# A change to a kernel

A Trainium2 kernel in Tile for eight cores. Each change is traced through the code before it is run; then its result is given, and at the end why.

## The inputs

From the reference program:

~~~python
kernel_name = 'mk_conv_preact_d2_conv_nchw128_fa776f'
_drawn_inputs = setup_float32
def setup_float32(seed: int = 0):
    np.random.seed(seed)
    _w = jnp.asarray
    def _rec_inputs():
        import jax
        import jax.numpy as jnp
        _gk = jax.random.key(0)
        x = -0.0003929 + 0.9999 * jax.random.normal(jax.random.fold_in(_gk, 1), (8, 128, 128, 128), jnp.float32)
        return x
    x = _rec_inputs()
    def _L0_conv_setup():
        import jax, jax.numpy as jnp
        import numpy as np
        HEADS = 4
        DIM_HEAD = 32
        DIM = 128
        HIDDEN = HEADS * DIM_HEAD
        key = jax.random.key(0)
        k1, k2, k3, k4 = jax.random.split(key, 4)
        B, C, H, W = (8, DIM, 128, 128)
        x = jax.random.normal(k1, (B, C, H, W), dtype=jnp.float32)
        w_qkv = jax.random.normal(k2, (3 * HIDDEN, DIM), dtype=jnp.float32) * (1.0 / np.sqrt(DIM))
        w_out = jax.random.normal(k3, (DIM, HIDDEN), dtype=jnp.float32) * (1.0 / np.sqrt(HIDDEN))
        b_out = jax.random.normal(k4, (DIM,), dtype=jnp.float32) * 0.01
        return {'x': x, 'w_qkv': w_qkv, 'w_out': w_out, 'b_out': b_out}
    _L0_conv_all = _L0_conv_setup()
    _L0_conv_in = {k: v for k, v in _L0_conv_all.items() if k in ('w_qkv', 'w_out', 'b_out', )}
    del _L0_conv_all
    def _L1_conv_setup():
        import jax, jax.numpy as jnp
        import numpy as np
        K = 3
        OUT = 128
        PAD = K // 2
        key = jax.random.key(0)
        k1, k2 = jax.random.split(key)
        x = jax.random.normal(k1, (32, 128, 56, 56), dtype=jnp.float32)
        weight = jax.random.normal(k2, (K * K * OUT, 128), dtype=jnp.float32) * 0.05
        return {'x': x, 'weight': weight}
    _L1_conv_all = _L1_conv_setup()
    _L1_conv_in = {k: v for k, v in _L1_conv_all.items() if k in ('weight', )}
    del _L1_conv_all
    return {
        "x": x,
        "L0_conv_w_qkv": _L0_conv_in["w_qkv"],
        "L0_conv_w_out": _L0_conv_in["w_out"],
        "L0_conv_b_out": _L0_conv_in["b_out"],
        "L1_conv_weight": _L1_conv_in["weight"],
    }
def setup_float32(seed=0):
    import zlib
    import numpy as np
    out = dict(_drawn_inputs(seed))
    spreads = {}
    factors = {'L0_conv_b_out': 6.295}
    for name, (base, spread) in spreads.items():
        noise = np.random.default_rng([zlib.crc32(name.encode()), seed]).standard_normal(out[name].shape)
        drawn = base * np.exp(spread * noise) if base else spread * noise
        out[name] = jnp.asarray(drawn.astype(out[name].dtype))
    for name, factor in factors.items():
        out[name] = (out[name] * factor).astype(out[name].dtype)
    return out
def setup_inputs():
    return {k: jnp.asarray(v).astype(jnp.bfloat16) for k, v in setup_float32(0).items()}
~~~

## The kernel

This version passes the check below. Lines that stand in the diff are not repeated here, as marked.

~~~python
# ... lines 1 to 22 stand in the diff
        a = ArmIdentity(k, n=128)
        if a.logical == want:
            return a
    raise AssertionError("no such core")
def kernel(tc, ins, outs):
    nc = tc.nc
    out = outs[0]
    x_in = ins["x"]
    wqkv, wout = ins["L0_conv_w_qkv"], ins["L0_conv_w_out"]
    bout, wconv = ins["L0_conv_b_out"], ins["L1_conv_weight"]
    eye = np.eye(128, dtype=np.float32)
# ... lines 34 to 284 stand in the diff
~~~

## The check

Each version is built for the chip and then run in the instruction-level simulator with its race detector on. The run must end, and the outputs must be finite and agree with the reference within bounds. A version can fail by a data race, a semaphore race, a deadlock, NaN or inf, wrong values, a read of memory that it has not written, or a refusal by the build. The simulator fills memory that was never written with NaN and refuses most reads of bytes that still belong to an earlier tile. Tile gives a tile its slot at its first write; tiles of one tag take their slots in the order in which the code first writes them, while other ready work may be reordered; a deadlock over slots is found when the kernel is built.

## Change 1, to the kernel above

~~~diff
--- before.py
+++ after.py
@@ -1,22 +1,27 @@
 import numpy as np
 import concourse.bass as bass
 import concourse.tile as tile
+from contextlib import ExitStack
 from concourse import mybir
-from concourse.libnrt import PhysicalAddress
+from concourse.libnrt import ArmIdentity
 from concourse.kernels.custom_comms.operand import get_peer_info
 F32 = mybir.dt.float32
 BF = mybir.dt.bfloat16
 ALU = mybir.AluOpType
 ACTF = mybir.ActivationFunctionType
 ENG = mybir.EngineType
+G = 4
+NR = G
+R = 128 // G
+PX = R * 128
+CR = 8
+NC = R // CR
+CPX = CR * 128
+NSLOT = 5
 HW = 16384
-NBLK = 128
-CH = 2048
-NCH = HW // CH
 def input_shard_spec():
-    return {"x": (("core_a", "core_b", "hbm"), None, None, None)}
+    return {}
 def _core_of_rank(arm, r):
-    from concourse.libnrt import ArmIdentity
     want = arm.logical - arm.logical % 8 + r
     base = int(arm) - int(arm) % 8
     for k in range(base, base + 8):
@@ -34,251 +39,386 @@
     ga = np.kron(np.eye(32, dtype=np.float32), np.full((4, 4), 0.25, np.float32))
     msk = np.kron(np.eye(4, dtype=np.float32), np.ones((32, 32), np.float32))
     consts = nc.inline_tensor(np.concatenate([eye, ga, msk], 1), name="consts_k")
-    pid_stage = nc.dram_tensor("stage_out", [8, 128, HW], BF)
-    from contextlib import ExitStack
+    edge = np.ones((8, 128, 4), np.float32)
+    for r in range(8):
+        edge[r, :, 0] = 0.0 if r % G == 0 else 1.0
+        edge[r, :, 1] = 0.0 if r % G == G - 1 else 1.0
+    edge[:, :, 2:4] = 1.0 - edge[:, :, 0:2]
+    edges = nc.inline_tensor(edge, name="edges_k")
+    pid = nc.partition_id()
+    h = pid % G
+    grp = pid // G
     es = ExitStack()
     with es:
         cst = es.enter_context(tc.sbuf_pool(name="cst", bufs=1))
         big = es.enter_context(tc.sbuf_pool(name="big", bufs=1))
-        sm = es.enter_context(tc.sbuf_pool(name="sm", bufs=1))
-        x = big.tile([128, HW], BF, name="x")
-        for j in range(NCH):
-            nc.sync.dma_start(out=x[:, j * CH:(j + 1) * CH],
-                              in_=x_in[0, :, j * 16:(j + 1) * 16, :].rearrange("c h w -> c (h w)"))
+        sm = es.enter_context(tc.sbuf_pool(name="sm", bufs=2))
+        ps = es.enter_context(tc.psum_pool(name="ps", bufs=1))
+        xs = []
+        for k in range(NR):
+            xk = big.tile([128, R + 2, 128], BF, name=f"x{k}")
+            xs.append(xk)
+        def load_x(k, parts):
+            n = R // parts
+            for j in range(parts):
+                nc.sync.dma_start(out=xs[k][:, 1 + j * n:1 + (j + 1) * n, :],
+                                  in_=x_in[bass.ds(grp * NR + k, 1), :, bass.ds(h * R + j * n, n), :].rearrange("b c h w -> c (b h) w"))
+        load_x(0, 4)
         ct = cst.tile([128, 384], F32, name="ct")
         nc.scalar.dma_start(out=ct[:], in_=consts[:, :])
         wq_l = cst.tile([128, 3, 128], BF, name="wq_l")
         nc.scalar.dma_start(out=wq_l[:], in_=wqkv[:, :].rearrange("(t d) c -> d t c", t=3))
+        ed = cst.tile([128, 4], F32, name="ed")
+        nc.scalar.dma_start(out=ed[:], in_=edges[bass.ds(pid, 1), :, :].rearrange("a p f -> p (a f)"))
+        load_x(1, 1)
         wo_l = cst.tile([128, 128], BF, name="wo_l")
         nc.scalar.dma_start(out=wo_l[:], in_=wout[:, :])
         bo = cst.tile([128, 1], BF, name="bo")
         nc.scalar.dma_start(out=bo[:], in_=bout[:].rearrange("(c o) -> c o", o=1))
         wc_l = cst.tile([128, 9, 128], BF, name="wc_l")
         nc.scalar.dma_start(out=wc_l[:], in_=wconv[:, :].rearrange("(t o) i -> o t i", t=9))
+        for k in range(2, NR):
+            load_x(k, 1)
+        for k in range(NR):
+            for (row, dst, mk) in (((h * R + 127) % 128, 0, 0), ((h * R + R) % 128, R + 1, 1)):
+                nc.sync.dma_start(out=xs[k][:, dst, :],
+                                  in_=x_in[bass.ds(grp * NR + k, 1), :, bass.ds(row, 1), :].rearrange("b c h w -> c (b h w)"))
         eyef, gaf, mskf = ct[:, 0:128], ct[:, 128:256], ct[:, 256:384]
         eyeb = cst.tile([128, 128], BF, name="eyeb")
         nc.vector.tensor_copy(out=eyeb[:], in_=eyef)
         onesf = cst.tile([128, 128], F32, name="onesf")
         nc.vector.memset(onesf[:], 1.0)
-        bof = cst.tile([128, 1], F32, name="bof")
-        nc.vector.tensor_copy(out=bof[:], in_=bo[:])
+        xTs = []
+        for i in range(2):
+            xt = big.tile([128, R, 130], BF, name=f"xT{i}")
+            nc.vector.memset(xt[:, :, 128:130], 1.0)
+            xTs.append(xt)
+        xTs = [xTs[k % 2] for k in range(NR)]
         wkT = cst.tile([128, 128], BF, name="wkT")
         wvT = cst.tile([128, 128], BF, name="wvT")
         woT = cst.tile([128, 128], BF, name="woT")
         wcT = cst.tile([128, 9, 128], BF, name="wcT")
-        xT = big.tile([128, NBLK, 130], BF, name="xT")
-        nc.gpsimd.memset(xT[:, :, 128:130], 1.0)
-        with tc.psum_pool(name="ps1", bufs=1) as ps1:
-            wt_ps = ps1.tile([128, 6, 128], BF, name="wt_ps", tag="tp", bufs=3)
+        ws = cst.tile([128, 9, 128], BF, name="ws")
+        bof = cst.tile([128, 1], F32, name="bof")
+        ex1 = [big.tile([128, G, 130], F32, name=f"exa{k}") for k in range(NR)]
+        ex2 = [big.tile([128, G, 130], F32, name=f"exb{k}") for k in range(NR)]
+        land = [big.tile([128, 7, CPX], BF, name=f"land{s}") for s in range(NSLOT)]
+        NSTEP = NR * NC
+        def weights_early():
+            wt_ps = ps.tile([128, 8, 128], BF, name="wt_ps", tag="wk", bufs=3)
             nc.tensor.transpose(wt_ps[:, 0], wq_l[:, 1], eyeb[:])
+            nc.vector.tensor_copy(out=wkT[:], in_=wt_ps[:, 0])
+        def weights_mid():
+            wt_ps = ps.tile([128, 8, 128], BF, name="wt_ps2", tag="wk", bufs=3)
             nc.tensor.transpose(wt_ps[:, 1], wq_l[:, 2], eyeb[:])
             nc.tensor.transpose(wt_ps[:, 2], wo_l[:], eyeb[:])
-            nc.vector.tensor_copy(out=wkT[:], in_=wt_ps[:, 0])
             nc.vector.tensor_copy(out=wvT[:], in_=wt_ps[:, 1])
             nc.vector.tensor_copy(out=woT[:], in_=wt_ps[:, 2])
-            gram = ps1.tile([128, 512], F32, name="gram")
-            for g in range(NBLK // 8):
-                tp = ps1.tile([128, 8, 128], BF, name="tp", tag="tp", bufs=3)
+            nc.vector.tensor_copy(out=bof[:], in_=bo[:])
+        def weights_late():
+            for q in range(3):
+                ctp = ps.tile([128, 8, 128], BF, name="ctp", tag="wk", bufs=3)
+                for t in range(3):
+                    nc.tensor.transpose(ctp[:, t], wc_l[:, q * 3 + t], eyeb[:])
+                nc.vector.tensor_copy(out=wcT[:, q * 3:(q + 1) * 3], in_=ctp[:, 0:3])
+            wr = cst.tile([128, 3, 3, 128], F32, name="wr")
+            wv4 = wcT[:].rearrange("p (a b) o -> p a b o", a=3)
+            for (ry, a0, a1) in ((0, 1, 2), (1, 0, 1), (2, 0, 1)):
+                nc.gpsimd.tensor_add(out=wr[:, ry], in0=wv4[:, a0], in1=wv4[:, a1])
+                if ry == 1:
+                    nc.gpsimd.tensor_add(out=wr[:, ry], in0=wr[:, ry], in1=wv4[:, 2])
+            ws4 = ws[:].rearrange("p (a b) o -> p a b o", a=3)
+            wtmp = cst.tile([128, 3, 128], F32, name="wtmp")
+            nc.gpsimd.tensor_add(out=ws4[:, :, 0], in0=wr[:, :, 1], in1=wr[:, :, 2])
+            nc.gpsimd.tensor_add(out=wtmp[:], in0=wr[:, :, 0], in1=wr[:, :, 1])
+            nc.gpsimd.tensor_copy(out=ws4[:, :, 2], in_=wtmp[:])
+            nc.gpsimd.tensor_add(out=ws4[:, :, 1], in0=wtmp[:], in1=wr[:, :, 2])
+        st = [dict() for _ in range(NR)]
+        def stage1(k):
+            gram = ps.tile([128, 512], F32, name="gram", tag="acc", bufs=2)
+            x, xT = xs[k], xTs[k]
+            for g in range(R // 8):
+                tp = ps.tile([128, 8, 128], BF, name="tp", tag="wk", bufs=3)
                 for b in range(8):
-                    blk = g * 8 + b
-                    nc.tensor.transpose(tp[:, b], x[:, blk * 128:(blk + 1) * 128], eyeb[:])
-                if g % 3 == 2:
+                    nc.tensor.transpose(tp[:, b], x[:, 1 + g * 8 + b, :], eyeb[:])
+                if g % 2 == 1:
                     nc.scalar.copy(out=xT[:, g * 8:(g + 1) * 8, 0:128], in_=tp[:])
                 else:
                     nc.vector.tensor_copy(out=xT[:, g * 8:(g + 1) * 8, 0:128], in_=tp[:])
                 for b in range(8):
                     blk = g * 8 + b
                     nc.tensor.matmul(gram[:, 0:129], lhsT=xT[:, blk, 0:128], rhs=xT[:, blk, 0:129],
-                                     start=(blk == 0), stop=(blk == NBLK - 1))
+                                     start=(blk == 0), stop=(blk == R - 1))
+            nc.vector.tensor_copy(out=ex1[k][:, 0, 0:129], in_=gram[:, 0:129])
+        def stats(k):
+            s = st[k]
+            gt = sm.tile([128, 129], F32, name="gt")
+            nc.vector.tensor_reduce(out=gt[:], in_=ex1[k][:, :, 0:129].rearrange("p g f -> p f g"),
+                                    axis=mybir.AxisListType.X, op=ALU.add)
             mE = sm.tile([128, 2], F32, name="mE")
-            nc.vector.tensor_scalar(out=mE[:, 0:1], in0=gram[:, 128:129], scalar1=1.0 / HW, scalar2=None, op0=ALU.mult)
+            nc.vector.tensor_scalar(out=mE[:, 0:1], in0=gt[:, 128:129], scalar1=1.0 / HW, scalar2=None, op0=ALU.mult)
             junk = sm.tile([128, 128], F32, name="junk")
-            nc.vector.tensor_tensor_reduce(out=junk[:], in0=gram[:, 0:128], in1=eyef, scale=1.0 / HW, scalar=0.0,
+            nc.vector.tensor_tensor_reduce(out=junk[:], in0=gt[:, 0:128], in1=eyef, scale=1.0 / HW, scalar=0.0,
                                            op0=ALU.mult, op1=ALU.add, accum_out=mE[:, 1:2])
-            g1p = ps1.tile([128, 512], F32, name="g1p", tag="misc", bufs=2)
+            g1p = ps.tile([128, 512], F32, name="g1p", tag="ms", bufs=1)
             nc.tensor.matmul(g1p[:, 0:2], lhsT=gaf, rhs=mE[:], start=True, stop=True)
             g1 = sm.tile([128, 2], F32, name="g1")
             nc.vector.tensor_copy(out=g1[:], in_=g1p[:, 0:2])
-            r1 = sm.tile([128, 1], F32, name="r1")
             gsq = sm.tile([128, 1], F32, name="gsq")
             nc.vector.tensor_mul(out=gsq[:], in0=g1[:, 0:1], in1=g1[:, 0:1])
-            nc.vector.scalar_tensor_tensor(out=r1[:], in0=g1[:, 1:2], scalar=1e-5, in1=gsq[:], op0=ALU.add, op1=ALU.subtract)
-            nc.scalar.activation(out=r1[:], in_=r1[:], func=ACTF.Sqrt)
-            nc.vector.reciprocal(out=r1[:], in_=r1[:])
+            ve = sm.tile([128, 1], F32, name="ve")
+            nc.vector.scalar_tensor_tensor(out=ve[:], in0=g1[:, 1:2], scalar=1e-5, in1=gsq[:], op0=ALU.add, op1=ALU.subtract)
+            ln = sm.tile([128, 1], F32, name="ln")
+            nc.scalar.activation(out=ln[:], in_=ve[:], func=ACTF.Ln)
+            r1 = sm.tile([128, 1], F32, name="r1")
+            nc.scalar.activation(out=r1[:], in_=ln[:], func=ACTF.Exp, scale=-0.5)
             wkTs = sm.tile([128, 128], BF, name="wkTs")
             nc.vector.tensor_scalar(out=wkTs[:], in0=wkT[:], scalar1=r1[:], scalar2=None, op0=ALU.mult)
+            s.update(gt=gt, mE=mE, g1=g1, r1=r1, wkTs=wkTs)
+        def stats_late(k):
+            s = st[k]
+            mE, g1, r1, gt = s["mE"], s["g1"], s["r1"], s["gt"]
             dg = sm.tile([128, 3, 128], F32, name="dg")
             nc.vector.tensor_scalar(out=dg[:, 0], in0=eyef, scalar1=mE[:, 0:1], scalar2=None, op0=ALU.mult)
             nc.vector.tensor_scalar(out=dg[:, 1], in0=eyef, scalar1=g1[:, 0:1], scalar2=None, op0=ALU.mult)
             nc.vector.tensor_scalar(out=dg[:, 2], in0=eyef, scalar1=r1[:], scalar2=None, op0=ALU.mult)
-            bcp = ps1.tile([128, 512], F32, name="bcp", tag="misc", bufs=2)
+            bcp = ps.tile([128, 512], F32, name="bcp", tag="ms", bufs=1)
             nc.tensor.matmul(bcp[:, 0:384], lhsT=onesf[:], rhs=dg[:].rearrange("p a b -> p (a b)"), start=True, stop=True)
             g1bc = sm.tile([128, 128], F32, name="g1bc")
-            nc.vector.tensor_copy(out=g1bc[:], in_=bcp[:, 128:256])
+            nc.scalar.copy(out=g1bc[:], in_=bcp[:, 128:256])
             wqs = sm.tile([128, 128], BF, name="wqs")
             nc.vector.tensor_tensor(out=wqs[:], in0=wq_l[:, 0], in1=bcp[:, 256:384], op=ALU.mult)
             covx = sm.tile([128, 130], F32, name="covx")
-            nc.vector.tensor_scalar(out=junk[:], in0=bcp[:, 0:128], scalar1=mE[:, 0:1], scalar2=None, op0=ALU.mult)
-            nc.vector.scalar_tensor_tensor(out=covx[:, 0:128], in0=gram[:, 0:128], scalar=1.0 / HW, in1=junk[:],
+            junk2 = sm.tile([128, 128], F32, name="junk2")
+            nc.vector.tensor_scalar(out=junk2[:], in0=bcp[:, 0:128], scalar1=mE[:, 0:1], scalar2=None, op0=ALU.mult)
+            nc.vector.scalar_tensor_tensor(out=covx[:, 0:128], in0=gt[:, 0:128], scalar=1.0 / HW, in1=junk2[:],
                                            op0=ALU.mult, op1=ALU.subtract)
             nc.vector.tensor_sub(out=covx[:, 128:129], in0=mE[:, 0:1], in1=g1[:, 0:1])
             nc.vector.tensor_copy(out=covx[:, 129:130], in_=g1[:, 0:1])
             gb = sm.tile([128, 1], F32, name="gb")
             nc.vector.tensor_add(out=gb[:], in0=g1[:, 0:1], in1=bof[:])
-        with tc.psum_pool(name="ps2", bufs=1) as ps2:
-            for q in range(3):
-                ctp = ps2.tile([128, 3, 128], BF, name="ctp", tag="ctp", bufs=1)
-                for t in range(3):
-                    nc.tensor.transpose(ctp[:, t], wc_l[:, q * 3 + t], eyeb[:])
-                nc.vector.tensor_copy(out=wcT[:, q * 3:(q + 1) * 3], in_=ctp[:])
-            pacc = ps2.tile([128, 512], F32, name="pacc")
-            eT = big.tile([128, NBLK, 128], BF, name="eT")
-            for g in range(NBLK // 4):
-                kp = ps2.tile([128, 4, 128], F32, name="kp", tag="kp", bufs=4)
+            s.update(g1bc=g1bc, wqs=wqs, covx=covx, gb=gb)
+        def stage2(k):
+            x, xT = xs[k], xTs[k]
+            wkTs = st[k]["wkTs"]
+            pacc = ps.tile([128, 512], F32, name="pacc", tag="acc", bufs=2)
+            eT = big.tile([128, R, 128], BF, name="eT", bufs=2)
+            for g in range(R // 4):
+                kp = ps.tile([128, 4, 128], F32, name="kp", tag="wk", bufs=3)
                 for b in range(4):
-                    blk = g * 4 + b
-                    nc.tensor.matmul(kp[:, b], lhsT=x[:, blk * 128:(blk + 1) * 128], rhs=wkTs[:], start=True, stop=True)
+                    nc.tensor.matmul(kp[:, b], lhsT=x[:, 1 + g * 4 + b, :], rhs=wkTs[:], start=True, stop=True)
                 nc.scalar.activation(out=eT[:, g * 4:(g + 1) * 4], in_=kp[:], func=ACTF.Exp)
                 for b in range(4):
                     blk = g * 4 + b
                     nc.tensor.matmul(pacc[:, 0:129], lhsT=eT[:, blk], rhs=xT[:, blk, 0:129],
-                                     start=(blk == 0), stop=(blk == NBLK - 1))
+                                     start=(blk == 0), stop=(blk == R - 1))
+            nc.vector.tensor_copy(out=ex2[k][:, 0, 0:129], in_=pacc[:, 0:129])
+        def chain(k):
+            s = st[k]
+            g1bc, wqs, covx, gb, r1 = s["g1bc"], s["wqs"], s["covx"], s["gb"], s["r1"]
+            def mt(n, dt=F32):
+                return ps.tile([128, n], dt, name="mp", tag="ms", bufs=1)
             P = sm.tile([128, 129], F32, name="P")
-            nc.vector.tensor_copy(out=P[:], in_=pacc[:, 0:129])
-        ws = cst.tile([128, 9, 128], BF, name="ws")
-        wr = cst.tile([128, 3, 3, 128], F32, name="wr")
-        wv4 = wcT[:].rearrange("p (a b) o -> p a b o", a=3)
-        for (ry, a0, a1) in ((0, 1, 2), (1, 0, 1), (2, 0, 1)):
-            nc.vector.tensor_add(out=wr[:, ry], in0=wv4[:, a0], in1=wv4[:, a1])
-            if ry == 1:
-                nc.vector.tensor_add(out=wr[:, ry], in0=wr[:, ry], in1=wv4[:, 2])
-        ws4 = ws[:].rearrange("p (a b) o -> p a b o", a=3)
-        wtmp = cst.tile([128, 3, 128], F32, name="wtmp")
-        nc.vector.tensor_add(out=ws4[:, :, 0], in0=wr[:, :, 1], in1=wr[:, :, 2])
-        nc.vector.tensor_add(out=wtmp[:], in0=wr[:, :, 0], in1=wr[:, :, 1])
-        nc.vector.tensor_copy(out=ws4[:, :, 2], in_=wtmp[:])
-        nc.vector.tensor_add(out=ws4[:, :, 1], in0=wtmp[:], in1=wr[:, :, 2])
-        wp = sm.tile([128, 9, 128], BF, name="wp")
-        bias9 = sm.tile([128, 9], F32, name="bias9")
-        with tc.psum_pool(name="ps3", bufs=1) as ps3:
+            nc.vector.tensor_reduce(out=P[:], in_=ex2[k][:, :, 0:129].rearrange("p g f -> p f g"),
+                                    axis=mybir.AxisListType.X, op=ALU.add)
             rS = sm.tile([128, 1], F32, name="rS")
             nc.vector.reciprocal(out=rS[:], in_=P[:, 128:129])
             pn = sm.tile([128, 128], BF, name="pn")
             nc.vector.scalar_tensor_tensor(out=pn[:], in0=P[:, 0:128], scalar=rS[:], in1=g1bc[:], op0=ALU.mult, op1=ALU.subtract)
-            pnTp = ps3.tile([128, 128], BF, name="pnTp", tag="m", bufs=2)
+            pnTp = mt(128, BF)
             nc.tensor.transpose(pnTp[:], pn[:], eyeb[:])
             pnT = sm.tile([128, 128], BF, name="pnT")
             nc.vector.tensor_scalar(out=pnT[:], in0=pnTp[:], scalar1=r1[:], scalar2=None, op0=ALU.mult)
-            cxp = ps3.tile([128, 128], F32, name="cxp", tag="m", bufs=2)
+            cxp = mt(128)
             nc.tensor.matmul(cxp[:], lhsT=pnT[:], rhs=wvT[:], start=True, stop=True)
             cx = sm.tile([128, 128], BF, name="cx")
             nc.vector.tensor_tensor(out=cx[:], in0=cxp[:], in1=mskf, op=ALU.mult)
-            up = ps3.tile([128, 128], F32, name="up", tag="m", bufs=2)
+            up = mt(128)
             nc.tensor.matmul(up[:], lhsT=cx[:], rhs=wqs[:], start=True, stop=True)
             u = sm.tile([128, 128], BF, name="u")
             nc.vector.tensor_copy(out=u[:], in_=up[:])
-            mp = ps3.tile([128, 2, 128], F32, name="mp", tag="m", bufs=2)
-            nc.tensor.matmul(mp[:, 0], lhsT=u[:], rhs=woT[:], start=True, stop=True)
-            nc.tensor.matmul(mp[:, 1], lhsT=woT[:], rhs=u[:], start=True, stop=True)
+            mp = mt(256)
+            nc.tensor.matmul(mp[:, 0:128], lhsT=u[:], rhs=woT[:], start=True, stop=True)
+            nc.tensor.matmul(mp[:, 128:256], lhsT=woT[:], rhs=u[:], start=True, stop=True)
             aT = sm.tile([128, 128], F32, name="aT")
-            nc.vector.tensor_add(out=aT[:], in0=mp[:, 0], in1=eyef)
+            nc.vector.tensor_add(out=aT[:], in0=mp[:, 0:128], in1=eyef)
             a = sm.tile([128, 128], F32, name="a")
-            nc.vector.tensor_add(out=a[:], in0=mp[:, 1], in1=eyef)
+            nc.vector.tensor_add(out=a[:], in0=mp[:, 128:256], in1=eyef)
             ab = sm.tile([128, 128], BF, name="ab")
             nc.scalar.copy(out=ab[:], in_=a[:])
-            acp = ps3.tile([128, 130], F32, name="acp", tag="m", bufs=2)
+            acp = mt(130)
             nc.tensor.matmul(acp[:], lhsT=aT[:], rhs=covx[:], start=True, stop=True)
             s2 = sm.tile([128, 2], F32, name="s2")
             vc = sm.tile([128, 1], F32, name="vc")
-            nc.vector.tensor_tensor_reduce(out=junk[:], in0=acp[:, 0:128], in1=a[:], scale=1.0, scalar=0.0,
+            junk3 = sm.tile([128, 128], F32, name="junk3")
+            nc.vector.tensor_tensor_reduce(out=junk3[:], in0=acp[:, 0:128], in1=a[:], scale=1.0, scalar=0.0,
                                            op0=ALU.mult, op1=ALU.add, accum_out=vc[:])
             nc.vector.tensor_add(out=s2[:, 0:1], in0=acp[:, 128:129], in1=gb[:])
             nc.vector.scalar_tensor_tensor(out=s2[:, 1:2], in0=s2[:, 0:1], scalar=s2[:, 0:1], in1=vc[:], op0=ALU.mult, op1=ALU.add)
-            g2p = ps3.tile([128, 2], F32, name="g2p", tag="m", bufs=2)
+            bp = sm.tile([128, 1], F32, name="bp")
+            nc.vector.tensor_sub(out=bp[:], in0=gb[:], in1=acp[:, 129:130])
+            g2p = mt(2)
             nc.tensor.matmul(g2p[:], lhsT=gaf, rhs=s2[:], start=True, stop=True)
             g2 = sm.tile([128, 2], F32, name="g2")
             nc.vector.tensor_copy(out=g2[:], in_=g2p[:])
+            gsq = sm.tile([128, 1], F32, name="gsq2")
+            nc.vector.tensor_mul(out=gsq[:], in0=g2[:, 0:1], in1=g2[:, 0:1])
+            ve = sm.tile([128, 1], F32, name="ve2")
+            nc.vector.scalar_tensor_tensor(out=ve[:], in0=g2[:, 1:2], scalar=1e-5, in1=gsq[:], op0=ALU.add, op1=ALU.subtract)
+            ln = sm.tile([128, 1], F32, name="ln2")
+            nc.scalar.activation(out=ln[:], in_=ve[:], func=ACTF.Ln)
             r2 = sm.tile([128, 1], F32, name="r2")
-            nc.vector.tensor_mul(out=gsq[:], in0=g2[:, 0:1], in1=g2[:, 0:1])
-            nc.vector.scalar_tensor_tensor(out=r2[:], in0=g2[:, 1:2], scalar=1e-5, in1=gsq[:], op0=ALU.add, op1=ALU.subtract)
-            nc.scalar.activation(out=r2[:], in_=r2[:], func=ACTF.Sqrt)
-            nc.vector.reciprocal(out=r2[:], in_=r2[:])
+            nc.scalar.activation(out=r2[:], in_=ln[:], func=ACTF.Exp, scale=-0.5)
             ar = sm.tile([128, 128], BF, name="ar")
             nc.vector.tensor_scalar(out=ar[:], in0=a[:], scalar1=r2[:], scalar2=None, op0=ALU.mult)
-            bp = sm.tile([128, 1], F32, name="bp")
-            nc.vector.tensor_sub(out=bp[:], in0=gb[:], in1=acp[:, 129:130])
             beta = sm.tile([128, 1], BF, name="beta")
             nc.vector.scalar_tensor_tensor(out=beta[:], in0=bp[:], scalar=g2[:, 0:1], in1=r2[:], op0=ALU.subtract, op1=ALU.mult)
+            wp = sm.tile([128, 9, 128], BF, name="wp")
             wcf = wcT[:].rearrange("p t o -> p (t o)")
             wpf = wp[:].rearrange("p t o -> p (t o)")
-            for q in range(3):
-                wpp = ps3.tile([128, 384], F32, name="wpp", tag="wpp", bufs=3)
+            for q in (1, 0, 2):
+                wpp = ps.tile([128, 384], F32, name="wpp", tag="wk", bufs=3)
                 if q != 1:
                     nc.tensor.matmul(wpp[:], lhsT=ar[:], rhs=wcf[:, q * 384:(q + 1) * 384], start=True, stop=True)
+                    nc.vector.tensor_copy(out=wpf[:, q * 384:(q + 1) * 384], in_=wpp[:])
                 else:
-                    for s in range(3):
-                        nc.tensor.matmul(wpp[:, s * 128:(s + 1) * 128], lhsT=ar[:],
-                                         rhs=wcf[:, 384 + s * 128:512 + s * 128], start=True, stop=(s != 1))
-                        if s == 1:
+                    for t in range(3):
+                        nc.tensor.matmul(wpp[:, t * 128:(t + 1) * 128], lhsT=ar[:],
+                                         rhs=wcf[:, 384 + t * 128:512 + t * 128], start=True, stop=(t != 1))
+                        if t == 1:
                             nc.tensor.matmul(wpp[:, 128:256], lhsT=ab[:], rhs=eyeb[:], start=False, stop=True)
-                if q == 1:
                     nc.scalar.copy(out=wpf[:, q * 384:(q + 1) * 384], in_=wpp[:])
-                else:
-                    nc.vector.tensor_copy(out=wpf[:, q * 384:(q + 1) * 384], in_=wpp[:])
-            b9p = ps3.tile([128, 9], F32, name="b9p", tag="m", bufs=2)
+            b9p = mt(9)
             for t in range(9):
                 nc.tensor.matmul(b9p[:, t:t + 1], lhsT=ws[:, t], rhs=beta[:], start=True, stop=True)
-            nc.vector.tensor_scalar(out=bias9[:], in0=b9p[:], scalar1=bp[:], scalar2=None, op0=ALU.add)
-        y = big.tile([128, HW], BF, name="y")
-        x3 = x[:].rearrange("p (h w) -> p h w", w=128)
-        y3 = y[:].rearrange("p (h w) -> p h w", w=128)
-        with tc.psum_pool(name="ps4", bufs=4) as ps4:
-            for t in range(16):
-                cp = ps4.tile([128, 8, 128], F32, name="cp")
-                for half in range(2):
-                    r0 = t * 8 + half * 4
-                    first = True
-                    taps = [(0, 0)] + [(dy, dx) for dy in (-1, 0, 1) for dx in (-1, 0, 1) if (dy, dx) != (0, 0)]
-                    for k, (dy, dx) in enumerate(taps):
-                        ra, rb = max(r0, -dy), min(r0 + 4, 128 - dy)
-                        ca, cb = max(0, -dx), min(128, 128 - dx)
-                        nc.tensor.matmul(cp[:, ra - t * 8:rb - t * 8, ca:cb],
-                                         lhsT=wp[:, (dy + 1) * 3 + dx + 1],
-                                         rhs=x3[:, ra + dy:rb + dy, ca + dx:cb + dx],
-                                         start=(k == 0), stop=(k == 8))
-                segs = [(0, 8, 1)]
-                if t == 0:
-                    segs = [(0, 1, 0), (1, 8, 1)]
-                if t == 15:
-                    segs = [(0, 7, 1), (7, 8, 2)]
+            b9 = sm.tile([128, 3, 3], F32, name="b9")
+            nc.vector.tensor_scalar(out=b9[:], in0=b9p[:].rearrange("p (a b) -> p a b", a=3), scalar1=bp[:], scalar2=None, op0=ALU.add)
+            bd = sm.tile([128, 3, 3], F32, name="bd")
+            for (ry, col) in ((0, 2), (2, 3)):
+                nc.vector.tensor_sub(out=bd[:, ry], in0=b9[:, ry], in1=b9[:, 1])
+                nc.vector.scalar_tensor_tensor(out=bd[:, ry], in0=bd[:, ry], scalar=ed[:, col:col + 1], in1=b9[:, 1],
+                                               op0=ALU.mult, op1=ALU.add)
+            nc.vector.tensor_copy(out=bd[:, 1], in_=b9[:, 1])
+            rb = sm.tile([128, 3, 128], F32, name="rb")
+            nc.scalar.copy(out=rb[:, :, 1:127], in_=bd[:, :, 1:2].to_broadcast([128, 3, 126]))
+            nc.scalar.copy(out=rb[:, :, 0:1], in_=bd[:, :, 0:1])
+            nc.scalar.copy(out=rb[:, :, 127:128], in_=bd[:, :, 2:3])
+            nc.vector.tensor_scalar(out=xs[k][:, 0, :], in0=xs[k][:, 0, :], scalar1=ed[:, 0:1], scalar2=None, op0=ALU.mult)
+            nc.vector.tensor_scalar(out=xs[k][:, R + 1, :], in0=xs[k][:, R + 1, :], scalar1=ed[:, 1:2], scalar2=None, op0=ALU.mult)
+            s.update(wp=wp, rb=rb)
+        ys = {}
+        taps = [(0, 0)] + [(dy, dx) for dy in (-1, 0, 1) for dx in (-1, 0, 1) if (dy, dx) != (0, 0)]
+        def conv(k, c):
+            wp, rb = st[k]["wp"], st[k]["rb"]
+            x = xs[k]
+            y = big.tile([128, CPX], BF, name="y", bufs=4)
+            ys[k, c] = y
+            y3 = y[:].rearrange("p (h w) -> p h w", w=128)
+            for t in range(CR // 4):
+                r0 = c * CR + t * 4
+                cp = ps.tile([128, 4, 128], F32, name="cp", tag="cv", bufs=2)
+                for i, (dy, dx) in enumerate(taps):
+                    ca, cb = max(0, -dx), min(128, 128 - dx)
+                    nc.tensor.matmul(cp[:, :, ca:cb], lhsT=wp[:, (dy + 1) * 3 + dx + 1],
+                                     rhs=x[:, 1 + r0 + dy:5 + r0 + dy, ca + dx:cb + dx],
+                                     start=(i == 0), stop=(i == 8))
+                segs = [(0, 4, 1)]
+                if r0 == 0:
+                    segs = [(0, 1, 0), (1, 4, 1)]
+                elif r0 == R - 4:
+                    segs = [(0, 3, 1), (3, 4, 2)]
                 for (a0, a1, ry) in segs:
-                    for (c0, c1, rx) in ((0, 1, 0), (1, 127, 1), (127, 128, 2)):
-                        o = y3[:, t * 8 + a0:t * 8 + a1, c0:c1]
-                        i = cp[:, a0:a1, c0:c1]
-                        bcol = bias9[:, ry * 3 + rx:ry * 3 + rx + 1]
-                        if t % 2 == 0:
-                            nc.scalar.activation(out=o, in_=i, func=ACTF.Identity, bias=bcol)
-                        else:
-                            nc.vector.tensor_scalar(out=o, in0=i, scalar1=bcol, scalar2=None, op0=ALU.add)
-        with tc.collective(replica_groups=[list(range(8))], shared_outs=[pid_stage[:, :, :]], sems=8) as cc:
+                    nc.vector.tensor_tensor(out=y3[:, t * 4 + a0:t * 4 + a1, :], in0=cp[:, a0:a1, :],
+                                            in1=rb[:, ry:ry + 1, :].to_broadcast([128, a1 - a0, 128]), op=ALU.add)
+        def send_ex(cc, ex, k, sem):
+            for arm in tc.SwitchCoreId([ENG.Pool], n=128):
+                rank = arm.logical % 8
+                for j in range(1, G):
+                    peer = get_peer_info(arm.pa, _core_of_rank(arm, rank ^ j).pa)
+                    cc.remote_dma(ex[k][:, j, 0:129], ex[k][:, 0, 0:129], remote_sem=cc.sems[sem],
+                                  pid=peer.peer_pid, routing_id=peer.peer_routing_id, dma_engine_mask=peer.peer_dma_mask)
+            n = 16 * (min(G, 4) - 1) + (32 if G == 8 else 0)
+            cc.wait_inc(cc.sems[sem], n, acquire=[ex[k][:, 1:G, :]])
+        def step_no(k, c):
+            return k * NC + c
+        def out_rows(img, hh, c):
+            r0 = hh * R + c * CR
+            return out[img, :, r0:r0 + CR, :].rearrange("c h w -> c (h w)")
+        def send_y(cc, k, c):
+            s = step_no(k, c)
+            slot = s % NSLOT
+            y = ys[k, c]
             for arm in tc.SwitchCoreId([ENG.Pool, ENG.SP], n=128):
                 rank = arm.logical % 8
-                dst = _core_of_rank(arm, 0)
                 if rank != 0:
-                    peer = get_peer_info(arm.pa, dst.pa)
-                    for j in range(NCH):
-                        cc.remote_dma(pid_stage[rank, :, j * CH:(j + 1) * CH], y[:, j * CH:(j + 1) * CH],
-                                      remote_sem=cc.sems[j], pid=peer.peer_pid, routing_id=peer.peer_routing_id,
-                                      dma_engine_mask=peer.peer_dma_mask)
+                    peer = get_peer_info(arm.pa, _core_of_rank(arm, 0).pa)
+                    if s >= NSLOT:
+                        cc.wait_inc(cc.sems[CRED + s % NCRED], 16 if rank < 4 else 8, block_collective=True)
+                    cc.remote_dma(land[slot][:, rank - 1, :], y[:], remote_sem=cc.sems[OUT + slot],
+                                  pid=peer.peer_pid, routing_id=peer.peer_routing_id, dma_engine_mask=peer.peer_dma_mask)
                 else:
-                    cc.wait_entry_barrier(synchronizes=[])
-                    for j in range(NCH):
-                        nc.sync.dma_start(out=out[0, :, j * 16:(j + 1) * 16, :].rearrange("c h w -> c (h w)"),
-                                          in_=y[:, j * CH:(j + 1) * CH])
-                    tot = sum(get_peer_info(_core_of_rank(arm, r).pa, arm.pa).peer_dma_mask.bit_count() for r in range(1, 8))
-                    for j in range(NCH):
-                        cc.wait_inc(cc.sems[j], tot, acquire=[pid_stage[:, :, j * CH:(j + 1) * CH]])
-                        for r in range(1, 8):
-                            nc.sync.dma_start(
-                                out=out[r, :, j * 16:(j + 1) * 16, :].rearrange("c h w -> c (h w)"),
-                                in_=pid_stage[r, :, j * CH:(j + 1) * CH])
+                    nc.sync.dma_start(out=out_rows(k, 0, c), in_=y[:])
+                    cc.wait_inc(cc.sems[OUT + slot], 3 * 16 + 4 * 8, acquire=[land[slot][:, :, :]])
+                    for r in range(1, 8):
+                        nc.sync.dma_start(out=out_rows((r // G) * NR + k, r % G, c), in_=land[slot][:, r - 1, :])
+        def credit(cc, s):
+            slot = s % NSLOT
+            for arm in tc.SwitchCoreId([ENG.Pool], n=128):
+                if arm.logical % 8 == 0:
+                    for r in range(1, 8):
+                        peer = get_peer_info(arm.pa, _core_of_rank(arm, r).pa)
+                        cc.remote_sem_update(cc.sems[CRED + s % NCRED], pid=peer.peer_pid, routing_id=peer.peer_routing_id,
+                                             dma_engine_mask=peer.peer_dma_mask, release=[land[slot][:, :, :]])
+        NCRED = NSLOT
+        E1, E2 = 0, NR
+        OUT = 2 * NR
+        CRED = OUT + NSLOT
+        allbuf = [e[:, :, :] for e in ex1 + ex2 + land]
+        with tc.collective(replica_groups=[list(range(8))], shared_outs=allbuf, sems=CRED + NCRED) as cc:
+            weights_early()
+            stage1(0)
+            send_ex(cc, ex1, 0, E1)
+            stage1(1)
+            send_ex(cc, ex1, 1, E1 + 1)
+            stats(0)
+            stage2(0)
+            send_ex(cc, ex2, 0, E2)
+            weights_mid()
+            stats_late(0)
+            stats(1)
+            stage2(1)
+            send_ex(cc, ex2, 1, E2 + 1)
+            weights_late()
+            chain(0)
+            stage1(2)
+            send_ex(cc, ex1, 2, E1 + 2)
+            steps = [(k, c) for k in range(NR) for c in range(NC)]
+            extra = {}
+            for k in range(1, NR):
+                extra.setdefault((k - 1, 0), []).append(("late", k))
+                extra.setdefault((k - 1, 1), []).append(("chain", k))
+                if k + 1 < NR:
+                    extra.setdefault((k - 1, 2), []).append(("s2", k + 1))
+                if k + 2 < NR:
+                    extra.setdefault((k - 1, 3), []).append(("s1", k + 2))
+            for (k, c) in steps:
+                conv(k, c)
+                for what, kk in extra.get((k, c), []):
+                    if what == "late":
+                        stats_late(kk)
+                    if what == "chain":
+                        chain(kk)
+                    if what == "s2":
+                        stats(kk)
+                        stage2(kk)
+                    if what == "s1":
+                        stage1(kk)
+                s = step_no(k, c)
+                if s >= NSLOT:
+                    credit(cc, s)
+                send_y(cc, k, c)
+                for what, kk in extra.get((k, c), []):
+                    if what == "s2":
+                        send_ex(cc, ex2, kk, E2 + kk)
+                    if what == "s1":
+                        send_ex(cc, ex1, kk, E1 + kk)
~~~

### Trace

1. The diff, in order.
 - Imports and constants: `G = 4`, `NR = 4`, `R = 32`, `CR = 8`, `NC = 4`, `NSLOT = 5`, and an empty shard spec.
 - Setup: an `edges` table, `pid`, `h`, `grp`; pools `cst`, `big`, `sm` (bufs 2) and one PSUM pool.
 - Loads: four bands of 34 rows, with halo rows by dynamic index.
 - Compute becomes functions over image `k`. PSUM tags are `wk` (3), `acc` (2), `ms` (1), `cv` (2).
 - Exchange: `send_ex` over `ex1`/`ex2`; `send_y` over `land`; `credit` flow control. There are 18 semaphores.
 - The driver interleaves `conv` with `extra` work for later images.

2. Indices. For rank 5, `h` is 1, `grp` is 1, and the images are 4 to 7, rows 32 to 63. The upper halo is `(32 + 127) % 128` = 31 and the lower is 64. For h = 0 the upper halo is row 127 and for h = 3 the lower is row 0. Both wrap in bounds. Is the wrapped row then used as data? `edge[r, :, 0] = 0.0 if r % G == 0` and the multiply of `xs[k][:, 0, :]` by `ed[:, 0:1]` in `chain(k)` zero it before `conv(k, …)`. Real x values are finite, so the product is 0. Rank 0 writes `out_rows((r // G) * NR + k, r % G, c)`: r = 5 gives image 4 + k, band 1, which matches.

3. Are all conv rows loaded? `x[:, 1 + r0 + dy:5 + r0 + dy]` runs from row 0 (r0 = 0, dy = -1) to row 33 (r0 = 28, dy = 1). Row 0 and `R + 1` = 33 are the halo DMAs, and rows 1 to 32 come from `load_x`. `load_x(0, 4)` uses pieces of 8 rows, the others one piece of 32.

4. PSUM. The bank count is 3 + 2 + 1 + 2 = 8, and every tile is at most 2048 bytes: `tp` is 8·128·2, `kp` and `cp` 4·128·4. Can `ms` with one slot deadlock? It is safe if all readers of the earlier one appear before a later `ms` tile is written. `g1p` is read by `g1`; `bcp` by `g1bc`, `wqs`, `junk2`; `acp` by `junk3`, `s2` and `bp`, and `bp` is now written before `g2p = mt(2)`. `g2p` is read by `g2`, and `b9p` by `b9`. Each is finished before its successor.

5. Accumulation flags. The skill's PSUM page says a first matmul clears bits over the whole bank in its quadrants. `gram` and `pacc` each hold one group in their own bank. In `cp`, tap (0,0) covers all 512 columns with start, and the rest add onto subsets. In `wpp` for q = 1 the t = 1 pair runs back to back before t = 2 starts, so no partial sum is open when bits are cleared.

6. `sm` slots with two buffers. `wp(2)` is written in `chain(2)` at (1,1) and needs `wp(0)`, last read at conv (0,3). `wp(3)` at (2,1) needs `wp(1)`, last read at (1,3). `r1(2)` at (0,2) needs `r1(0)`, read last in `chain(0)` before the loop. `r1(3)` at (1,2) needs `r1(1)`, read last at (0,1). `covx(2)` at (1,0) follows `chain(0)`. `xTs[0]` is rewritten by `stage1(2)` after `stage2(0)`; `xTs[1]` by `stage1(3)` at (0,3) after `stage2(1)`. All releases precede the reuse in code order.

7. Driver dependencies. `stats(2)` and `stage2(2)` run at (0,2), after `send_ex(cc, ex1, 2, …)`. `stage1(3)` runs at (0,3), `stage2(3)` at (1,2), `stats_late(3)` at (2,0), `chain(3)` at (2,1). `chain(1)` at (0,1) follows the send of `ex2[1]`. `wcT` and `ws` are written by `weights_late` before `chain(0)`; `woT`, `wvT` and `bof` by `weights_mid` before `stats_late(0)`. No name is read before it is written.

8. `send_ex`. Rank r writes slot j of rank r^j, for j = 1 to 3, so each peer fills a different slot and stays inside the group of four. The wait is 16·3 = 48. Does the value agree with the engine masks? `send_y` uses 16 for ranks 1 to 3 and 8 for ranks 4 to 7 in both directions, consistent with 16 inside a group. The mask values themselves are not printed. Each image has its own semaphores (0 to 3 and 4 to 7), so no two rounds share one. The reduces read columns 0:129, exactly those sent; column 129 is never read.

9. `land` and credits, with sixteen steps. Step 0 uses slot 0 without credit. At step 5 rank 0 calls `credit`, whose `release=[land[slot][:, :, :]]` orders it behind step 0's output DMAs. Ranks wait for 16 or 8 on semaphore `CRED + 0`, then write slot 0. Can step 5's OUT increment meet step 0's wait? A rank sends step 5 only after that credit, and the credit follows rank 0's wait of 3·16 + 4·8 = 80. Step 10's credit likewise needs all step 5 sends, each behind the step 5 credit wait. Step 15 repeats this. Each semaphore has one round in flight.

10. Deadlock across cores. At step s every core runs conv, `credit`, `send_y`, then any `send_ex`. Rank 0's wait for step s needs peers' sends, which need credit s, issued before that wait. Peers' `send_ex` waits follow their own sends, and rank 0 reaches its `send_ex` after step s drains. The order is one for all cores, so no cycle appears. `y` has four slots; `y(s)` waits for the send of s-4, issued earlier.

11. SBUF bytes. `big`: x 34816, xT 16640, ex 16640, land 71680, eT 16384, y 8192, total 164352. `cst` is 17248. `sm` is 12800 per set, 25600. The sum is 207200 against about 212,800, leaving about 5,600 bytes. It fits.

12. Operand rules. Gpsimd work in `weights_late` touches only SBUF. The conv evacuation `tensor_tensor` has one PSUM input (`cp`) and one SBUF input (`rb` broadcast). `tensor_tensor_reduce` on `acp` pairs it with SBUF `a`. Segments: r0 = 0 gives row 0 bias class 0, and r0 = 28 gives row 3 class 2; `bd` returns class 1 unless the edge flag is 1. Values agree with the earlier nine biases. `Ln` then `Exp` with scale -0.5 gives the reciprocal root.

13. The entry barrier. `wait_entry_barrier` is gone, and it stood only in rank 0's arm, which then sent nothing. Earlier senders called `remote_dma` with no such line, and now every core sends through `send_ex` first. The barrier's inner working is not printed; nothing shown makes a remote write hit a buffer in other use, since `ex1`, `ex2` and `land` have their own slots.

14. Weighing. No fault was followed to a failure. The riskiest new access is the remote write into a reused `land` slot, closed by `release=[land[slot][:, :, :]]` with the credit wait. Remaining doubt lies in mask counts and collective internals. The forecast is a pass.

Verdict before the run: it passes the check (chance of passing: 72 in 100).

### Result

The version passed the check.

## Why change 1 passed

A near version failed with a semaphore race:

~~~text
concourse.bass_interp.WorkerRaceCondition: Worker process crashed during simulation: 2 (exit code 1), 3 (exit code 1), 4 (exit code 1), 8 (exit code 1)
Worker 2 raised bass_rust.SemaphoreRace: core 0 (I-6766) increments semaphore 115:collective_14_88 from 16 to 32 and is ordered neither after Pool (I-49052)'s wait for it >= 16 nor after core 0 (I-5266) (incremented it to 16), which that wait counted: on hardware it may land first and be what that wait saw instead.
(The other workers' errors are in this exception's `raised`, and on stderr.)
~~~

From that version to this one:

~~~diff
--- before.py
+++ after.py
@@ -370,5 +370,5 @@
                         cc.remote_sem_update(cc.sems[CRED + s % NCRED], pid=peer.peer_pid, routing_id=peer.peer_routing_id,
                                              dma_engine_mask=peer.peer_dma_mask, release=[land[slot][:, :, :]])
-        NCRED = 2
+        NCRED = NSLOT
         E1, E2 = 0, NR
         OUT = 2 * NR
~~~

The weak point is flow control on `land`, where a credit semaphore is used again by a later step. In `credit`, `release=[land[slot][:, :, :]]` makes a credit follow rank 0's reads of that slot's previous step.

With `NCRED = NSLOT`, steps 5 and 10 share both slot 0 and one credit semaphore. The step 10 credit follows the reads of step 5's data. Those reads need all 80 counts, and each sender posted its share behind its `block_collective=True` wait for the step 5 credit. The reuse is ordered after the wait.

With `NCRED = 2`, steps 5 and 7 share a semaphore but use slots 0 and 2. The step 7 credit only follows the reads of step 2, so nothing orders it after a peer's wait for credit 5, or after credit 5 landing. The message says so: core 0's increment from 16 to 32 is ordered neither after Pool's wait for >= 16 nor after the increment to 16. It does not name the steps; likely they are 5 and 7, or 6 and 8. The rule comes from the message and the detector's treatment of unordered remote increments.

On a chip. No chip run of this version is shown, and a pass in the simulator leaves that open.

The trace in hindsight. The forecast was right. Step 9 decided it: "Step 10's credit likewise needs all step 5 sends, each behind the step 5 credit wait" is the chain, and with `NCRED = 2` it no longer joins successive uses of one semaphore. It did not ask what a smaller `NCRED` would do.

Step 10 is false in "rank 0 reaches its `send_ex` after step s drains": rank 0's `cc.wait_inc` in `send_y` lacks `block_collective=True`, so it executes nothing and the later accesses of `land[slot]` wait. The waits with `block_collective=True` are the peers' credit waits.

Step 11's total, 207200 bytes, recounts. Steps 8 and 13 rested on unprinted mask values and barrier internals; the pass settles both for the simulator only.

To carry over. When credits for a ring of buffers rotate over their own semaphores, check that each credit is ordered after the wait that consumed the previous credit on the same semaphore, or after the increments that this wait counted; here the first holds because the credit count equals the slot count, so the release of that slot carries the order.
